# A change to a kernel

A Trainium2 kernel in Tile. Each change is traced through the code before it is run; then its result is given, and at the end why.

## The inputs

From the reference program:

~~~python
kernel_name = 'mk_xattn_ffn_d1_seqx_r2_7bd3d2'
~~~

The reference program's inputs, by name, type and shape:

~~~text
x: float32 [4, 1024, 1024]
ctx_2048: float32 [4, 1024, 1024]
mask_BxS2_ik0: int32 [4, 1024]
L0_xattn_Wq: float32 [1024, 1024]
L0_xattn_bq: float32 [1024]
L0_xattn_Wk: float32 [1024, 1024]
L0_xattn_bk: float32 [1024]
L0_xattn_Wv: float32 [1024, 1024]
L0_xattn_bv: float32 [1024]
L0_xattn_Wo: float32 [1024, 1024]
L0_xattn_bo: float32 [1024]
L0_xattn_ln_gamma: float32 [1024]
L0_xattn_ln_beta: float32 [1024]
L0_xattn_residual_scale: float32 []
L0_ffn_gate_weight: float32 [64, 1024]
L0_ffn_w_gate: float32 [64, 1024, 384]
L0_ffn_w_up: float32 [64, 1024, 384]
L0_ffn_w_down: float32 [64, 384, 1024]
~~~

## The kernel

This version passes the check below. Parts that the changes do not touch are left out, as marked.

~~~python
import numpy as np
import concourse.bass as bass
import concourse.tile as tile
from concourse import mybir
from concourse.masks import make_identity
F32 = mybir.dt.float32
F16 = mybir.dt.float16
I32 = mybir.dt.int32
U32 = mybir.dt.uint32
AF = mybir.ActivationFunctionType
ALU = mybir.AluOpType
AX = mybir.AxisListType
PSUM = bass.MemoryType.PSUM
P = 128
B, S, H = 4, 1024, 1024
NTOK = B * S
KC = H // P
NH, HD = 16, 64
# ... lines 19 to 27 stand in the diff
EM50 = float(np.exp(np.float32(-50.0)))
class Ctx:
    pass
def constants(tc, g, a, pool):
# ... lines 32 to 38 left out
    g.idf = pool.tile([P, P], F32, name="idf")
    make_identity(nc, g.idf)
    g.iota_e = pool.tile([P, NE], F32, name="iota_e")
# ... lines 42 to 56 stand in the diff
        nc.scalar.dma_start(out=l[NE * CAP:].rearrange("(p r) c -> p (r c)", p=1), in_=z[0:1, :2 * P])
def phase1(tc, g, a, fast):
    nc = tc.nc
    nch = 2 if fast else 8
    nq = 1024 if fast else 512
    ntk = nch * P
    tk0 = S - ntk
    nqt = nq // P
    kb = min(ntk, 512)
    nunit = NTOK // nq
    nmask = S - ntk
    fl = "f" if fast else "g"
# ... lines 69 to 75 stand in the diff
        def row16(name):
            return rp.tile([P, 2 * H], F16, tag="row16", name=name, bufs=3)
        def pj(name, dt=F32):
            return pp.tile([P, 512], dt, tag="pj", name=name, bufs=2)
        def split_weight(name, src, scratch, u):
            w2 = rp.tile([P, 2 * H], F16, tag="w2", name=name, bufs=11)
            if u == 0:
                wr = row32("wr")
# ... lines 84 to 87 left out
            else:
                nc.sync.dma_start(out=w2, in_=scratch)
            return w2
        def ln1(r0):
# ... lines 92 to 98 stand in the diff
        nc.vector.tensor_scalar(bqk, bqk, WS, None, ALU.mult)
        mi = cp.tile([P, B, KC], I32, name="mi")
        nc.scalar.dma_start(out=mi, in_=a["maskT"])
        emx = cp.tile([P, B, KC], F32, name="emx")
# ... lines 103 to 106 left out
        bet = cp.tile([P, H], F32, name="bet")
# ... lines 108 to 112 left out
        def late_constants():
# ... lines 114 to 119 left out
            nc.vector.tensor_scalar(rsc, rs, 1.0 / (WS * WS), None, ALU.mult)
            gt = row32("gt")[:, :KC * NE]
            nc.scalar.dma_start(out=gt, in_=a["gateT"].rearrange("p k e -> p (k e)"))
# ... lines 123 to 135 stand in the diff
                cr = row32("cr").rearrange("p (k t) -> p k t", t=ntk)
                nc.sync.dma_start(out=cr, in_=a["ctxT"][b, :, k:k + kg, tk0:])
                nc.scalar.copy(cTh[:, k:k + kg], cr)
# ... lines 139 to 145 stand in the diff
                xT.append(xt)
            sch = None
            if fast:
                sc = sp.tile([P, KC], F32, tag="sc", name="sc")
                for k in range(KC):
                    cr = row32("cm")
# ... lines 152 to 159 left out
        def projections(i, w2, ui):
            hp = i % KC
            cTh, cTl, xT, sch = ui
            wh = {j: w2[j][:, 0] for j in w2}
            wl = {j: w2[j][:, 1] for j in w2}
            kh = [bp.tile([P, ntk], F16, tag=f"kh{h}", name=f"kh{h}", bufs=2 if fast else 1) for h in range(2)]
            kl = [bp.tile([P, ntk], F16, tag=f"kl{h}", name=f"kl{h}", bufs=2 if fast else 1) for h in range(2)]
            v = bp.tile([P, nch, 2, HD + 1], F32, tag="v", name="v", bufs=2 if fast else 1)
            qs = [bp.tile([P, nq], F16, tag="qs", name=f"qs{h}", bufs=4 if fast else 2) for h in range(2)]
            svb = sp.tile([P, 2, HD + 1], F32, tag="svb", name="svb", bufs=2) if fast else None
# ... lines 170 to 228 left out
        def attention(i, ops, cx):
# ... lines 230 to 244 left out
            def pv(h):
                for q0 in range(0, nqt, 4):
                    ps = pp.tile([P, 4, P], F32, tag="pv", name="pv", bufs=2)
# ... lines 248 to 250 left out
                    cr = bp.tile([P, 4, HD + 1], F32, tag="cr", name="cr", bufs=2)
# ... lines 252 to 258 left out
                    ch = cx[q0 // 4][:, :, o0:o0 + HD]
# ... lines 260 to 262 left out
        def oproj(u, cx, wo):
            st = {}
            def A(t):
# ... lines 266 to 277 left out
                st[t] = d
            def Bs(t):
                d = st[t]
                r0 = u * nq + t * P
# ... lines 282 to 293 stand in the diff
                st[t] = x2T
            def C(t):
                x2T = st.pop(t)
                ps = pj("psg")
                n = 0
                for k in range(KC):
# ... lines 300 to 306 stand in the diff
                    if 0 <= t < nqt:
                        (main if i < nqt else tail).append(lambda f=f, t=t: f(t))
            return main, tail
# ... lines 310 to 315 left out
        ops, pieces = projections(0, w, ui)
# ... lines 317 to 321 left out
        for i in range(nidx):
            u, hp = divmod(i, KC)
            if hp == 0:
                cx = [rp.tile([P, 4, 2 * H], F16, tag="cx", name=f"cx{u}_{j}", bufs=nqt // 4) for j in range(nqt // 4)]
            att = attention(i, ops, cx)
            pieces = []
            if i + 1 < nidx:
                if hp == KC - 1:
                    ui = unit_inputs(u + 1)
                ops, pieces = projections(i + 1, w, ui)
            if hp == KC - 1:
                wo = [split_weight(f"wo{j}", a["woT"][j], a["wos"][j], u) for j in range(KC)]
# ... lines 334 to 341 left out
            if u + 1 < nunit and hp < KC - 1:
                for t in range(hp * nqt // (KC - 1), (hp + 1) * nqt // (KC - 1)):
                    ln1((u + 1) * nq + t * P)
            if hp == KC - 1:
                main, pend = oproj(u, cx, wo)
                for f in main:
# ... lines 348 to 382 stand in the diff
        def ln1(r0):
# ... lines 384 to 390 stand in the diff
        nc.vector.tensor_scalar(bqk, bqk, WS, None, ALU.mult)
        mi = cp.tile([P, B, KC], I32, name="mi")
        nc.scalar.dma_start(out=mi, in_=a["maskT"])
# ... lines 394 to 398 left out
        bet = cp.tile([P, H], F32, name="bet")
        rbo = cp.tile([P, H], F32, name="rbo")
        rs = cp.tile([P, 1], F32, name="rs")
# ... lines 402 to 410 stand in the diff
            nc.scalar.dma_start(out=rbo, in_=a["bo"].partition_broadcast(P))
            nc.scalar.dma_start(out=rs, in_=a["rs"].partition_broadcast(P))
            nc.vector.tensor_scalar(rs, rs, 0.0, 0.3, ALU.max, ALU.min)
            nc.vector.tensor_scalar(rbo, rbo, rs, None, ALU.mult)
            nc.vector.tensor_scalar(rsc, rs, 1.0 / (WS * WS), None, ALU.mult)
            gt = row32("gt")[:, :KC * NE]
            nc.scalar.dma_start(out=gt, in_=a["gateT"].rearrange("p k e -> p (k e)"))
# ... lines 418 to 424 stand in the diff
            nc.sync.dma_start(out=cr, in_=a["ctxT"][b, :, ks, TK0:])
            nc.scalar.copy(cth[:, ks], cr)
            nc.vector.tensor_tensor(ctl[:, ks], cr, cth[:, ks], ALU.subtract)
        csum = {}
        def context_sum(b, k):
# ... lines 430 to 438 stand in the diff
                nc.vector.tensor_tensor(sch[:, 1], sc, sch[:, 0], ALU.subtract)
                csum[b] = sch
        def halves(h):
# ... lines 442 to 449 stand in the diff
            def pk():
                ps = pj("psk")
# ... lines 452 to 463 left out
            def pv():
# ... lines 465 to 476 left out
            def masked():
# ... lines 478 to 486 left out
                nc.tensor.matmul(ps[:, P:2 * P], lhsT=sv.to_broadcast([P, P]), rhs=g.idf, start=True, stop=True)
                nc.gpsimd.memset(svb[:, :, HD:HD + 1], TK0 * EM50)
                nc.vector.tensor_scalar(svb[:, :, :HD], ps[:, P:2 * P].rearrange("p (h d) -> p h d", h=2), EM50, None, ALU.mult)
# ... lines 490 to 508 stand in the diff
                nc.scalar.activation(qs[h][hs, :], ps[hs, :], AF.Identity, bias=bb)
                nc.vector.scalar_tensor_tensor(qs[h][ot, :], ps[hs, :], bb, qs[h][hs, :], ALU.add, ALU.subtract)
            return qs
# ... lines 512 to 548 stand in the diff
            cT, d = st[u, t]
            hs = slice(hf * 512, hf * 512 + 512)
            ps = pp.tile([P, 512], F32, tag="po", name="pso", bufs=2)
            n = 0
            for hp in range(KC):
                for (kk, o) in ((hp, 0), (hp, H), (KC + hp, 0)):
                    nc.tensor.matmul(ps, lhsT=cT[:, kk], rhs=wo[hp][:, o + hf * 512:o + hf * 512 + 512], start=n == 0, stop=n == 3 * KC - 1)
                    n += 1
# ... lines 557 to 575 stand in the diff
            st[u, t] = x2T
        def gates(u, t):
            x2T = st.pop((u, t))
            ps = pj("psg")
            n = 0
            for k in range(KC):
# ... lines 582 to 636 stand in the diff
                for k in ((0, 1), (2, 3), (4, 5), (6, 7))[hp // 2] if hp % 2 else ():
                    at(i, context_sum, b + 1, k)
            if i + 2 < NI:
                wq[i + 2] = load_weight((i + 2) % KC, 0, i + 2 < KC)
# ... lines 641 to 647 stand in the diff
            if hp == KC - 1 and u + 1 < NU:
                turn_inputs(u + 1)
            late = slots.pop(i, [])
            early = [x for x in late if x[0] in (turn_context, project_out)]
            late = [x for x in late if x not in early]
# ... lines 653 to 659 left out
            qk(i, 1, q.pop(i))
            for f, args in early:
                f(*args)
            pv(i, 1, cx)
            if hp == KC - 1:
                nextq()
            for j in range(max(len(kp), len(late))):
# ... lines 667 to 746 stand in the diff
    NR = NE * CAP // P
    g.ids = pool.tile([P, NG * P], I32, name="ids")
    g.wts = pool.tile([P, NG * P], F32, name="wts")
# ... lines 750 to 752 left out
    with tc.tile_pool(name="tb", bufs=1) as tp, tc.tile_pool(name="tbp", bufs=2, space=PSUM) as pp:
        def small(name, n, dt=F32):
            return tp.tile([P, n], dt, name=name)
        def ceil_div(dst, src, add, mul, shift, n, name):
            ti = small(name, n, I32)
            V.tensor_scalar(ti, src, float(add), float(mul), ALU.add, ALU.mult)
            V.tensor_scalar(ti, ti, shift, None, ALU.logical_shift_right)
            V.tensor_copy(dst, ti)
        nb = small("nb", NE)
# ... lines 762 to 767 left out
        excl = small("excl", NE)
        V.tensor_tensor(excl, incl, nb, ALU.subtract)
        tot = incl[:, NE - 1:NE]
# ... lines 771 to 785 stand in the diff
        def b3(t):
            return t.unsqueeze(1).to_broadcast([P, NG, NE])
# ... lines 788 to 799 left out
        base = small("base", NG)
# ... lines 801 to 810 left out
        fl = small("fl", NG)
# ... lines 812 to 820 left out
        for gi in range(NG):
            acc = None
            for i in range(NL):
                gt = tp.tile([P, P, 2], F32, tag=f"gt{i}", name=f"gt{i}", bufs=2)
                nc.gpsimd.indirect_dma_start(out=gt.rearrange("p r c -> p (r c)"), out_offset=None, in_=a[f"lst{i}"].rearrange("(n r) c -> n (r c)", r=P), in_offset=bass.IndirectOffsetOnAxis(ap=rowi[:, gi:gi + 1], axis=0))
                if acc is None:
                    acc = gt
# ... lines 828 to 836 left out
class Sem:
# ... lines 838 to 840 left out
    def inc(self, inst, k=1):
        inst.then_inc(self.s, k)
        self.n += k
        return self.n
# ... lines 845 to 851 stand in the diff
    with tc.tile_pool(name=f"e{p0}", bufs=1) as wp, \
            tc.tile_pool(name=f"q{p0}", bufs=1, space=PSUM) as pp:
        def ring(n, shape, dt, name, pool=wp):
# ... lines 855 to 862 stand in the diff
        hb = ring(2, [P, FI], F32, "h")
        hh = ring(2, [P, 2 * FI], F16, "hh")
        hT = ring(3, [P, 2 * FC, P], F16, "hT")
        yo = ring(2, [P, H], F32, "yo")
        junk = wp.tile([P, nchunk // 2 + 2], F32, name="junk")
        pg = ring(2, [P, FI], F32, "pg", pp)
        pu = ring(2, [P, FI], F32, "pu", pp)
        py = ring(2, [P, H], F32, "py", pp)
# ... lines 871 to 879 stand in the diff
            if key in done:
                sem, n = done[key]
                eng.wait_ge(sem.s, n)
        def mark(key, sem, inst, k=1):
            done[key] = (sem, sem.inc(inst, k))
        def flag(eng, q):
            return eng.value_load(g.freg[0:1, q:q + 1], min_val=0, max_val=1)
# ... lines 887 to 897 stand in the diff
            mark(("raw", i), s_r[i % NRAW], inst, 16)
        def hi(i):
# ... lines 900 to 908 stand in the diff
            with nc.Else():
                mark(("hi", i), s_hi, ACT.copy(spot(i), junk[0:1, nchunk // 2 + 1:]))
        def lo(i):
# ... lines 912 to 919 stand in the diff
            with nc.Else():
                mark(("lo", i), s_lo, DVE.memset(spot(nchunk + i), 0.0))
# ... lines 922 to 926 left out
        def xturn(p):
            need(SP, ("xg", p))
            need(SP, ("g1", p - 3))
            mark(("xT", p), s_x[p % 3], SP.dma_start_transpose(out=xT[p % 3], in_=xg[p % 2]), 16)
        def gemm1(p):
# ... lines 932 to 945 stand in the diff
            t = p % 2
            need(ACT, ("g1", p))
            need(ACT, ("hl", p - 2))
# ... lines 949 to 957 left out
            need(SP, ("g2", p - 3))
            mark(("hT", p), s_t[p % 3], SP.dma_start_transpose(out=hT[p % 3], in_=hh[t]), 16)
        def gemm2(p):
# ... lines 961 to 974 stand in the diff
            t = p % 2
            need(ACT, ("g2", p))
            need(ACT, ("acc", p - 2))
            mark(("y", p), s_y, ACT.activation(yo[t], py[t], AF.Copy, scale=g.wts[:, p:p + 1]))
            need(POOL, ("y", p))
            need(POOL, ("acc", p - 1))
# ... lines 981 to 988 stand in the diff
                if ok(p - SK - 1):
# ... lines 990 to 1005 stand in the diff
            for sem in s_g + s_x + s_r + s_t + s_a + [s_hi, s_lo]:
                SP.wait_ge(sem.s, sem.n)
INS = ["x", "ctxT", "maskT", "wqkv", "woT", "bqkv", "bv", "bo", "gamma", "beta", "rs", "gateT", "wexp"]
# ... lines 1009 to 1011 left out
def program(tc, a):
    nc = tc.nc
    g = Ctx()
    with tc.tile_pool(name="cst", bufs=1) as pool:
        constants(tc, g, a, pool)
        with tc.tile_pool(name="mk", bufs=1) as mp, tc.tile_pool(name="mkp", bufs=1, space=PSUM) as mpp:
# ... lines 1018 to 1030 left out
        early = nc.values_load(g.mreg[0:1, 0:1], min_val=0, max_val=P)
# ... lines 1032 to 1035 left out
        with tc.tile_pool(name="tab", bufs=1) as tab:
# ... lines 1037 to 1049 left out
    a["acc"] = nc.dram_tensor("out_acc", (NROW, H), F32, kind="ExternalOutput").ap()
# ... lines 1051 to 1079 left out
~~~

## The check

Each version is built for the chip and then run in the instruction-level simulator with its race detector on. The run must end, and the outputs must be finite and agree with the reference within bounds. A version can fail by a data race, a semaphore race, a deadlock, NaN or inf, wrong values, a read of memory that it has not written, or a refusal by the build. The simulator fills memory that was never written with NaN and refuses most reads of bytes that still belong to an earlier tile. Tile gives a tile its slot at its first write; tiles of one tag take their slots in the order in which the code first writes them, while other ready work may be reordered; a deadlock over slots is found when the kernel is built. The race detector takes semaphore waits and drains, with what follows from them, as order. Queue order serves between TensorE's matmuls and transposes, except in the row-tile case below; on another engine it does not order a compute instruction's write after an earlier compute instruction's read, whatever the distance. It also counts as data races, when nothing orders them, two engines on one PSUM bank and 32-partition quadrant, reads included; two matmuls from different row tiles of one tiling mode into one bank and quadrant; and two Pool instructions in which different Q7 cores both read or both write the same 16 partitions, the cores being counted from each operand's start partition. A wait on an engine's compute instruction covers its earlier compute instructions. Most reads of SBUF or PSUM bytes last written under another tensor's name are refused, padding included.

## Change 1, to the kernel above

~~~diff
--- before.py
+++ after.py
@@ -19,9 +19,13 @@
 NE, TOPK, FI = 64, 8, 384
 FC = FI // P
 CAP = NTOK
-NL = 4
+NL = 3
 DUMMY = NTOK
 NROW = NTOK + P
+CW = KC * FI
+NPOS = 3 * 107
+NMAIN = 3 * 96
+NG = 3
 EPS = 1e-5
 WS = 64.0
 E50 = float(np.exp(np.float32(50.0)))
@@ -42,15 +46,36 @@
     nc.gpsimd.iota(g.iota_e, pattern=[[1, NE]], base=0, channel_multiplier=0, allow_small_or_imprecise_dtypes=True)
     g.iota_p = pool.tile([P, 1], F32, name="iota_p")
     nc.gpsimd.iota(g.iota_p, pattern=[[0, 1]], base=0, channel_multiplier=1, allow_small_or_imprecise_dtypes=True)
+    pos = pool.tile([P, NG], F32, name="pos")
+    nc.gpsimd.iota(pos, pattern=[[P, NG]], base=0, channel_multiplier=1, allow_small_or_imprecise_dtypes=True)
+    q = pool.tile([P, NG], F32, name="posq")
+    qi = pool.tile([P, NG], I32, name="posi")
+    g.j0 = pool.tile([P, NG], F32, name="j0")
+    g.j2 = pool.tile([P, NG], F32, name="j2")
+    g.ip = pool.tile([P, NG], F32, name="ip")
+    g.iv = pool.tile([P, NG], F32, name="iv")
+    nc.vector.tensor_scalar(q, pos, -3.0, 0.0, ALU.add, ALU.max)
+    nc.vector.tensor_scalar(qi, q, 21846.0, None, ALU.mult)
+    nc.vector.tensor_scalar(qi, qi, 16, None, ALU.logical_shift_right)
+    nc.vector.tensor_copy(g.ip, qi)
+    nc.vector.scalar_tensor_tensor(q, g.ip, -3.0, q, ALU.mult, ALU.add)
+    nc.vector.tensor_scalar(g.j0, q, 0.0, None, ALU.is_equal)
+    nc.vector.tensor_scalar(g.j2, q, 2.0, None, ALU.is_equal)
+    nc.vector.scalar_tensor_tensor(g.ip, g.j0, 3.0, g.ip, ALU.mult, ALU.add)
+    nc.vector.tensor_tensor(g.ip, g.ip, pos, ALU.min)
+    nc.vector.scalar_tensor_tensor(g.iv, g.j0, -3.0, g.ip, ALU.mult, ALU.add)
+    nc.vector.tensor_scalar(g.iv, g.iv, 1.0, None, ALU.add)
+    g.W0 = [pool.tile([P, 3 * CW], F16, name=f"W0{x}") for x in range(2)]
     g.carry = pool.tile([P, NE], F32, name="carry")
     nc.vector.tensor_scalar(g.carry, g.iota_e, float(CAP), None, ALU.mult)
-def prefill(tc, a, pool, nb):
+def prefill(tc, a, pool, nb, i):
     nc = tc.nc
     z = pool.tile([P, H], F32, tag="row32", name="z", bufs=nb)
     nc.gpsimd.memset(z, 0.0)
-    nc.scalar.dma_start(out=a["acc"][NTOK:NROW, :], in_=z)
-    nc.scalar.dma_start(out=a["x2h"][NTOK:NROW, :], in_=z.bitcast(F16))
-    for i in range(NL):
+    if i == NL:
+        nc.scalar.dma_start(out=a["acc"][NTOK:NROW, :], in_=z)
+        nc.scalar.dma_start(out=a["x2h"][NTOK:NROW, :], in_=z.bitcast(F16))
+    else:
         l = a[f"lst{i}"]
         l4 = l[:NE * CAP].rearrange("(p n r) c -> p n (r c)", p=P, r=H // 2)
         nc.scalar.dma_start(out=l4, in_=z.unsqueeze(1).to_broadcast([P, NE * CAP // P // (H // 2), H]))
@@ -69,7 +94,7 @@
     with tc.tile_pool(name="c1" + fl, bufs=1) as cp, \
             tc.tile_pool(name="b1" + fl, bufs=2) as bp, \
             tc.tile_pool(name="r1" + fl, bufs=1) as rp, \
-            tc.tile_pool(name="s1" + fl, bufs=3) as sp, \
+            tc.tile_pool(name="s1" + fl, bufs=2) as sp, \
             tc.tile_pool(name="ps1" + fl, bufs=2, space=PSUM) as pp:
         def row32(name):
             return rp.tile([P, H], F32, tag="row32", name=name, bufs=5)
@@ -92,7 +117,7 @@
             x = row32("x")
             nc.sync.dma_start(out=x, in_=a["x"][r0:r0 + P, :])
             xh = row16("xh")
-            layernorm(nc, sp, x, xh, nc.gpsimd)
+            drive(layernorm(nc, sp, x, xh, nc.gpsimd))
             nc.scalar.dma_start(out=a["xs"][r0:r0 + P, :], in_=xh)
         bqk = cp.tile([P, 3, KC], F32, name="bqk")
         nc.scalar.dma_start(out=bqk, in_=a["bqkv"])
@@ -123,13 +148,14 @@
             gt3 = gt.rearrange("p (k e) -> p k e", e=NE)
             nc.vector.tensor_scalar(gth, gt3, WS, None, ALU.mult)
             nc.vector.scalar_tensor_tensor(gtl, gt3, WS, gth, ALU.mult, ALU.subtract)
-            prefill(tc, a, rp, 5)
+            for i in range(NL + 1):
+                prefill(tc, a, rp, 5, i)
         def load_weights(i):
             u, hp = divmod(i, KC)
             return {j: split_weight(f"w2_{j}", a["wqkv"][hp, j], a["w2s"][hp, j], u).rearrange("p (a k c) -> p a k c", a=2, c=P) for j in (1, 2, 0)}
         def unit_inputs(u):
             b = u * nq // S
-            cTh = rp.tile([P, KC, ntk], F16, tag="cTh", name="cTh")
+            cTh = g.W0[1][:, :KC * ntk].rearrange("p (k t) -> p k t", k=KC)
             cTl = rp.tile([P, KC, ntk], F16, tag="cTl", name="cTl")
             kg = H // ntk
             for k in range(0, KC, kg):
@@ -139,7 +165,7 @@
                 nc.vector.tensor_tensor(cTl[:, k:k + kg], cr, cTh[:, k:k + kg], ALU.subtract)
             xT = []
             for i in range(nqt // 4):
-                xt = rp.tile([P, 4, 2 * KC, P], F16, tag="xT", name=f"xT{u}_{i}", bufs=nqt // 4)
+                xt = g.W0[0][:, :8 * H].rearrange("p (t k c) -> p t k c", t=4, c=P)
                 for t in range(4):
                     r0 = u * nq + (i * 4 + t) * P
                     nc.sync.dma_start_transpose(out=xt[:, t], in_=a["xs"][r0:r0 + P, :])
@@ -282,12 +308,12 @@
                 x = row32("xr")
                 nc.sync.dma_start(out=x, in_=a["x"][r0:r0 + P, :])
                 nc.gpsimd.tensor_tensor(x, x, bet, ALU.add)
-                mv = moments(nc, sp, d)
+                mv = run(moments(nc, sp, d))
                 nc.vector.scalar_tensor_tensor(d, d, mv[:, 0:1], gam, ALU.subtract, ALU.mult)
                 nc.vector.scalar_tensor_tensor(d, d, mv[:, 1:2], x, ALU.mult, ALU.add)
                 nc.scalar.dma_start(out=a["acc"][r0:r0 + P, :], in_=d)
                 xh = row16("x2")
-                layernorm(nc, sp, d, xh, nc.vector)
+                drive(layernorm(nc, sp, d, xh, nc.vector))
                 nc.scalar.dma_start(out=a["x2h"][r0:r0 + P, :], in_=xh)
                 x2T = row16("x2T").rearrange("p (k t) -> p k t", t=P)
                 nc.sync.dma_start_transpose(out=x2T, in_=xh)
@@ -300,7 +326,7 @@
                     for (kk, gg) in ((k, gth), (KC + k, gth), (k, gtl)):
                         nc.tensor.matmul(ps[:, :NE], lhsT=x2T[:, kk, :], rhs=gg[:, k], start=n == 0, stop=n == 3 * KC - 1)
                         n += 1
-                route(tc, g, a, sp, pj, ps, u * nq + t * P, sp.tile([P, 8, NE], F32, tag="eq", name="eq", bufs=1))
+                drive(route(tc, g, a, sp, pj, ps, u * nq + t * P, sp.tile([P, 8, NE], F32, tag="eq", name="eq", bufs=1)))
             main, tail = [], []
             for i in range(nqt + 2):
                 for f, t in ((A, i), (Bs, i - 1), (C, i - 2)):
@@ -348,35 +374,55 @@
                     f()
         for f in pend:
             f()
+        for j in range(3 * CW // H):
+            preload(tc, g, a, j, row32("wr"))()
 def phase1_fast(tc, g, a):
     nc = tc.nc
     NQ = 512
     NT = NQ // P
+    units = [(u * NQ, NQ) for u in range((NTOK - 512) // NQ)]
+    for nq in [512]:
+        units.append((units[-1][0] + units[-1][1], nq))
     NCH = 2
     NTK = NCH * P
     TK0 = S - NTK
-    NU = NTOK // NQ
+    NU = len(units)
     UB = S // NQ
     with tc.tile_pool(name="c1", bufs=1) as cp, \
             tc.tile_pool(name="r1", bufs=1) as rp, \
             tc.tile_pool(name="s1", bufs=2) as sp, \
             tc.tile_pool(name="ps1", bufs=2, space=PSUM) as pp:
+        wo = [cp.tile([P, 2 * H], F16, name=f"wo{j}") for j in range(KC)]
+        cth = cp.tile([P, KC, NTK], F16, name="cth")
+        ctl = cp.tile([P, KC, NTK], F16, name="ctl")
         def row32(name):
             return rp.tile([P, H], F32, tag="row32", name=name, bufs=4)
         def row16(name):
             return rp.tile([P, 2 * H], F16, tag="row16", name=name, bufs=3)
         def pj(name):
             return pp.tile([P, 512], F32, tag="pj", name=name, bufs=2)
-        def split(w2, src):
-            wr = row32("wr")
+        def split(w2, src, eng, wr=None):
+            if wr is None:
+                wr = row32("wr")
             nc.sync.dma_start(out=wr, in_=src)
             nc.scalar.activation(w2[:, :H], wr, AF.Copy, scale=WS)
-            nc.vector.scalar_tensor_tensor(w2[:, H:], wr, WS, w2[:, :H], ALU.mult, ALU.subtract)
-        def load_weight(hp, j, first):
-            w2 = rp.tile([P, 2 * H], F16, tag="wq" if j == 0 else "wkv", name=f"w{j}", bufs=2 if j == 0 else 3)
+            if eng is nc.gpsimd:
+                nc.scalar.activation(wr, wr, AF.Copy, scale=WS)
+                eng.tensor_tensor(w2[:, H:], wr, w2[:, :H], ALU.subtract)
+            else:
+                eng.scalar_tensor_tensor(w2[:, H:], wr, WS, w2[:, :H], ALU.mult, ALU.subtract)
+        spare = list(wo)
+        def early32(name):
+            spare.append(spare.pop(0))
+            return spare[-1].bitcast(F32)
+        NI = NU * KC
+        def load_weight(hp, j, first, w2=None, save=1):
+            if w2 is None:
+                w2 = rp.tile([P, 2 * H], F16, tag="wq" if j == 0 else "wkv", name=f"w{j}", bufs=2 if j == 0 else 3)
             if first:
-                split(w2, a["wqkv"][hp, j])
-                nc.scalar.dma_start(out=a["w2s"][hp, j], in_=w2)
+                split(w2, a["wqkv"][hp, j], nc.gpsimd if j == 2 and (hp % 2 or save == 1) else nc.vector, early32("we") if save == 2 else None)
+                if first == save:
+                    nc.scalar.dma_start(out=a["w2s"][hp, j], in_=w2)
             else:
                 nc.sync.dma_start(out=w2, in_=a["w2s"][hp, j])
             return w2.rearrange("p (a k c) -> p a k c", a=2, c=P)
@@ -384,7 +430,7 @@
             x = row32("x")
             nc.sync.dma_start(out=x, in_=a["x"][r0:r0 + P, :])
             xh = row16("xh")
-            layernorm(nc, sp, x, xh, nc.gpsimd)
+            drive(layernorm(nc, sp, x, xh, nc.gpsimd))
             nc.scalar.dma_start(out=a["xs"][r0:r0 + P, :], in_=xh)
         bqk = cp.tile([P, 3, KC], F32, name="bqk")
         nc.scalar.dma_start(out=bqk, in_=a["bqkv"])
@@ -402,9 +448,6 @@
         rsc = cp.tile([P, 1], F32, name="rsc")
         gth = cp.tile([P, KC, NE], F16, name="gth")
         gtl = cp.tile([P, KC, NE], F16, name="gtl")
-        wo = [cp.tile([P, 2 * H], F16, name=f"wo{j}") for j in range(KC)]
-        cth = cp.tile([P, KC, NTK], F16, name="cth")
-        ctl = cp.tile([P, KC, NTK], F16, name="ctl")
         def late_constants():
             nc.scalar.dma_start(out=gam, in_=a["gamma"].partition_broadcast(P))
             nc.scalar.dma_start(out=bet, in_=a["beta"].partition_broadcast(P))
@@ -418,7 +461,6 @@
             gt3 = gt.rearrange("p (k e) -> p k e", e=NE)
             nc.vector.tensor_scalar(gth, gt3, WS, None, ALU.mult)
             nc.vector.scalar_tensor_tensor(gtl, gt3, WS, gth, ALU.mult, ALU.subtract)
-            prefill(tc, a, rp, 4)
         def context(b, kk):
             cr = row32("cr").rearrange("p (k t) -> p k t", t=NTK)
             ks = slice(kk, kk + H // NTK)
@@ -430,9 +472,12 @@
             if k == 0:
                 csum[b] = sp.tile([P, KC], F32, tag="sc", name="sc")
             sc = csum[b]
-            cr = row32("cm")
+            cr = early32("cm") if b == 0 else row32("cm")
             nc.sync.dma_start(out=cr[:, :TK0], in_=a["ctxT"][b, :, k, :TK0])
-            nc.vector.tensor_reduce(sc[:, k:k + 1], cr[:, :TK0], AX.X, ALU.add)
+            if k % 2:
+                nc.scalar.activation(cr[:, :TK0], cr[:, :TK0], AF.Copy, accum_out=sc[:, k:k + 1])
+            else:
+                nc.vector.tensor_reduce(sc[:, k:k + 1], cr[:, :TK0], AX.X, ALU.add)
             if k == KC - 1:
                 sch = sp.tile([P, 2, KC], F16, tag="sch", name="sch")
                 nc.vector.tensor_copy(sch[:, 0], sc)
@@ -442,8 +487,8 @@
             return slice(64 * h, 64 * h + 64), slice(64 - 64 * h, 128 - 64 * h)
         kv = {}
         def keys_values(b, hp, wk, wv):
-            kh = [rp.tile([P, NTK], F16, tag=f"kh{h}", name=f"kh{h}", bufs=KC) for h in range(2)]
-            kl = [rp.tile([P, NTK], F16, tag=f"kl{h}", name=f"kl{h}", bufs=KC) for h in range(2)]
+            kk = g.W0[1][:, hp * 4 * NTK:(hp + 1) * 4 * NTK].rearrange("p (x t) -> p x t", x=4)
+            kh, kl = [kk[:, 0], kk[:, 1]], [kk[:, 2], kk[:, 3]]
             v = rp.tile([P, NCH, 2, HD + 1], F32, tag="v", name="v", bufs=KC)
             svb = rp.tile([P, 2, HD + 1], F32, tag="svb", name="svb", bufs=KC)
             kv[b, hp] = kh, kl, v, svb
@@ -490,19 +535,23 @@
             return [pk, pv, masked]
         xT = {}
         def turn_inputs(u):
-            xT[u] = rp.tile([P, NT, 2 * KC, P], F16, tag="xT", name="xT", bufs=1)
-            for t in range(NT):
-                r0 = u * NQ + t * P
+            xT[u] = g.W0[0][:, :NT * 2 * H].rearrange("p (t k c) -> p t k c", t=NT, c=P)
+            s0, nq = units[u]
+            for t in range(nq // P):
+                r0 = s0 + t * P
                 nc.sync.dma_start_transpose(out=xT[u][:, t], in_=a["xs"][r0:r0 + P, :])
         def queries(i, wq):
             u, hp = divmod(i, KC)
-            ps = pj("psq")
+            nq = units[u][1]
+            nt = nq // P
+            ps = pj("psq")[:, :nq]
             n = 0
             for k in range(KC):
                 for (w, kk) in ((0, k), (0, KC + k), (1, k)):
-                    nc.tensor.matmul(ps, lhsT=wq[:, w, k], rhs=xT[u][:, :, kk, :], start=n == 0, stop=n == 3 * KC - 1)
+                    nc.tensor.matmul(ps, lhsT=wq[:, w, k], rhs=xT[u][:, :nt, kk, :], start=n == 0, stop=n == 3 * KC - 1)
                     n += 1
-            qs = [rp.tile([P, NQ], F16, tag="qs", name=f"qs{h}", bufs=4) for h in range(2)]
+            q0 = NT * 2 * H
+            qs = [g.W0[i % 2][:, q0 + h * NQ:q0 + h * NQ + nq] for h in range(2)]
             for h in range(2):
                 hs, ot = halves(h)
                 bb = bqk[hs, 0, hp:hp + 1]
@@ -512,37 +561,46 @@
         pes = {}
         def qk(i, h, qs):
             u, hp = divmod(i, KC)
-            b = u // UB
+            s0, nq = units[u]
+            b = s0 // S
             kh, kl, v, svb = kv[b, hp]
             pes[h] = []
             for c in range(NCH):
-                s = pp.tile([P, NQ], F32, tag="s", name="s", bufs=2)
+                s = pp.tile([P, NQ], F32, tag="s", name="s", bufs=2)[:, :nq]
                 for j, kk in enumerate((kh, kl)):
                     nc.tensor.matmul(s, lhsT=kk[h][:, c * P:(c + 1) * P], rhs=qs[h], start=j == 0, stop=j == 1)
-                p = rp.tile([P, NQ], F32, tag="pe", name="pe", bufs=2 * NCH)
+                p = rp.tile([P, NQ], F32, tag="pe", name="pe", bufs=2 * NCH)[:, :nq]
                 pes[h].append(p)
                 nc.scalar.activation(p, s, AF.Exp, scale=0.125 / (WS * WS))
                 nc.vector.tensor_scalar(p, p, EM50, emx[:, b, TK0 // P + c:TK0 // P + c + 1], ALU.max, ALU.min)
         def pv(i, h, cx):
             u, hp = divmod(i, KC)
-            kh, kl, v, svb = kv[u // UB, hp]
-            ps = pp.tile([P, NT, P], F32, tag="pv", name="pv", bufs=2)
-            for t in range(NT):
+            s0, nq = units[u]
+            nt = nq // P
+            kh, kl, v, svb = kv[s0 // S, hp]
+            ps = pp.tile([P, NT, P], F32, tag="pv", name="pv", bufs=2)[:, :nt]
+            for t in range(nt):
                 for c in range(NCH):
                     nc.tensor.matmul(ps[:, t, :HD + 1], lhsT=pes[h][c][:, t * P:(t + 1) * P], rhs=v[:, c, h], start=c == 0, stop=c == NCH - 1)
-            cr = rp.tile([P, NT, HD + 1], F32, tag="crow", name="crow", bufs=2)
-            nc.vector.tensor_tensor(cr, ps[:, :, :HD + 1], svb[:, h].unsqueeze(1).to_broadcast([P, NT, HD + 1]), ALU.add)
+            cr = rp.tile([P, NT, HD + 1], F32, tag="crow", name="crow", bufs=2)[:, :nt]
+            nc.vector.tensor_tensor(cr, ps[:, :, :HD + 1], svb[:, h].unsqueeze(1).to_broadcast([P, nt, HD + 1]), ALU.add)
             nc.vector.reciprocal(cr[:, :, HD:], cr[:, :, HD:])
-            nc.vector.tensor_tensor(cr[:, :, :HD], cr[:, :, :HD], cr[:, :, HD:].to_broadcast([P, NT, HD]), ALU.mult)
+            nc.vector.tensor_tensor(cr[:, :, :HD], cr[:, :, :HD], cr[:, :, HD:].to_broadcast([P, nt, HD]), ALU.mult)
             o0 = hp * P + h * HD
-            ch = cx[:, :, o0:o0 + HD]
+            ch = cx[:, :nt, o0:o0 + HD]
             nc.scalar.copy(ch, cr[:, :, :HD])
-            nc.gpsimd.tensor_tensor(cx[:, :, H + o0:H + o0 + HD], cr[:, :, :HD], ch, ALU.subtract)
-        st = {}
+            eng = nc.vector if i == NI - 1 else nc.gpsimd
+            eng.tensor_tensor(cx[:, :nt, H + o0:H + o0 + HD], cr[:, :, :HD], ch, ALU.subtract)
+        st, xres = {}, {}
         def turn_context(u, t, cx):
             cT = rp.tile([P, 2 * KC, P], F16, tag="cT", name="cT", bufs=2)
             nc.sync.dma_start_transpose(out=cT, in_=cx[:, t])
             st[u, t] = cT
+            x = rp.tile([P, 2 * H], F16, tag="wq", name="xr", bufs=2).bitcast(F32) if u == NU - 1 else row32("xr")
+            r0 = units[u][0] + t * P
+            nc.sync.dma_start(out=x, in_=a["x"][r0:r0 + P, :])
+            nc.gpsimd.tensor_tensor(x, x, bet, ALU.add)
+            xres[u, t] = x
         def project_out(u, t, hf):
             if hf == 0:
                 st[u, t] = (st[u, t], row32("d"))
@@ -557,19 +615,19 @@
             nc.vector.scalar_tensor_tensor(d[:, hs], ps, rsc, rbo[:, hs], ALU.mult, ALU.add)
         def add_delta(u, t):
             d = st[u, t][1]
-            r0 = u * NQ + t * P
-            x = row32("xr")
-            nc.sync.dma_start(out=x, in_=a["x"][r0:r0 + P, :])
-            nc.gpsimd.tensor_tensor(x, x, bet, ALU.add)
-            mv = moments(nc, sp, d)
+            r0 = units[u][0] + t * P
+            x = xres.pop((u, t))
+            mv = yield from moments(nc, sp, d)
             nc.vector.scalar_tensor_tensor(d, d, mv[:, 0:1], gam, ALU.subtract, ALU.mult)
+            yield
             nc.vector.scalar_tensor_tensor(d, d, mv[:, 1:2], x, ALU.mult, ALU.add)
+            yield
             nc.scalar.dma_start(out=a["acc"][r0:r0 + P, :], in_=d)
             st[u, t] = d
         def ln2(u, t):
-            r0 = u * NQ + t * P
+            r0 = units[u][0] + t * P
             xh = row16("x2")
-            layernorm(nc, sp, st[u, t], xh, nc.gpsimd)
+            yield from layernorm(nc, sp, st[u, t], xh, nc.vector if u == NU - 1 else nc.gpsimd)
             nc.scalar.dma_start(out=a["x2h"][r0:r0 + P, :], in_=xh)
             x2T = row16("x2T").rearrange("p (k t) -> p k t", t=P)
             nc.sync.dma_start_transpose(out=x2T, in_=xh)
@@ -582,55 +640,64 @@
                 for (kk, gg) in ((k, gth), (KC + k, gth), (k, gtl)):
                     nc.tensor.matmul(ps[:, :NE], lhsT=x2T[:, kk, :], rhs=gg[:, k], start=n == 0, stop=n == 3 * KC - 1)
                     n += 1
-            route(tc, g, a, sp, pj, ps, u * NQ + t * P, rp.tile([P, NQ], F32, tag="pe", name="eq", bufs=2 * NCH).rearrange("p (k e) -> p k e", e=NE))
+            yield from route(tc, g, a, sp, pj, ps, units[u][0] + t * P, rp.tile([P, NQ], F32, tag="pe", name="eq", bufs=2 * NCH).rearrange("p (k e) -> p k e", e=NE))
+        w, wq, q = {}, {}, {}
+        ev = rp.tile([P, NT, 2 * H], F16, tag="cx", name="ev", bufs=2)
+        def early_weights(hp):
+            for j in (1, 2):
+                w[hp, j] = load_weight(hp, j, True, ev[:, hp % NT] if j == 2 else None, 2)
         ln1(0)
-        w = {}
-        for j in (1, 2):
-            w[0, j] = load_weight(0, j, True)
-        ln1(P)
+        early_weights(0)
         context(0, 0)
         context(0, H // NTK)
+        ln1(P)
+        early_weights(1)
         ln1(2 * P)
-        for k in range(KC // 2):
-            context_sum(0, k)
         ln1(3 * P)
-        for k in range(KC // 2, KC):
-            context_sum(0, k)
-        turn_inputs(0)
-        wq = {0: load_weight(0, 0, True)}
+        held = []
         for hp in range(KC):
-            for f in keys_values(0, hp, w[hp, 1], w[hp, 2]):
+            pieces = keys_values(0, hp, w[hp, 1], w[hp, 2])
+            for f in pieces[:2]:
                 f()
-            if hp + 1 < KC:
-                for j in (1, 2):
-                    w[hp + 1, j] = load_weight(hp + 1, j, True)
+            for k in range(3 * hp, min(3 * hp + 3, KC)):
+                context_sum(0, k)
+            held.append(pieces[2])
+            while held and hp >= 2:
+                held.pop(0)()
+            if 1 < hp + 2 < KC:
+                early_weights(hp + 2)
             if hp == 3:
-                q = {0: queries(0, wq.pop(0))}
+                wq[0] = load_weight(0, 0, True)
+                turn_inputs(0)
+            if hp == 6:
+                q[0] = queries(0, wq.pop(0))
                 wq[1] = load_weight(1, 0, True)
         late_constants()
         slots = {}
         def at(i, f, *args):
             slots.setdefault(i, []).append((f, args))
-        NI = NU * KC
         for i in range(NI):
             u, hp = divmod(i, KC)
-            b, ub = divmod(u, UB)
+            b = units[u][0] // S
+            ub = u - b * UB
             if hp == 0:
                 cx = rp.tile([P, NT, 2 * H], F16, tag="cx", name="cx", bufs=2)
-            if hp % 2 == 0 and u > 0:
+            if hp % 2 == 0 and 0 < u and hp // 2 < units[u - 1][1] // P:
                 at(i, turn_context, u - 1, hp // 2, cxp)
             if hp == KC - 1:
-                for t in range(NT):
+                for t in range(units[u][1] // P):
                     k = i + 1 + 2 * t
                     at(k + 1, project_out, u, t, 0)
                     at(k + 2, project_out, u, t, 1)
                     at(k + 2, add_delta, u, t)
                     at(k + 3, ln2, u, t)
                     at(k + 5, gates, u, t)
+            if 0 <= i - 9 <= NL:
+                at(i, prefill, tc, a, rp, 4, i - 9)
             if u == 0:
-                at(i, lambda j: split(wo[j], a["woT"][j]), hp)
-            if u + 1 < NU and hp in (0, 2, 3, 5):
-                at(i, ln1, (u + 1) * NQ + (0, 2, 3, 5).index(hp) * P)
+                at(i, lambda j: split(wo[j], a["woT"][j], nc.gpsimd), hp)
+            if u + 1 < NU and hp in (0, 1, 3, 4)[:units[u + 1][1] // P]:
+                at(i, ln1, units[u + 1][0] + (0, 1, 3, 4).index(hp) * P)
             if ub == 0 and b + 1 < B:
                 if hp in (1, 2):
                     at(i, context, b + 1, (hp - 1) * H // NTK)
@@ -641,7 +708,7 @@
             kp = []
             if ub == 1 and b + 1 < B:
                 for j in (1, 2):
-                    w[hp, j] = load_weight(hp, j, False)
+                    w[hp, j] = load_weight(hp, j, b == 0)
             if i > KC and ((i - 1) // KC) % UB == 1 and (i - 1) // KC // UB + 1 < B:
                 pb, php = (i - 1) // KC // UB + 1, (i - 1) % KC
                 kp = keys_values(pb, php, w[php, 1], w[php, 2])
@@ -667,80 +734,144 @@
                 if j < len(kp):
                     kp[j]()
                 if j < len(late):
-                    late[j][0](*late[j][1])
+                    f, args = late[j]
+                    r = f(*args)
+                    if r is not None:
+                        drive(r)
             if hp == KC - 1:
                 cxp = cx
-        for t in range(NT):
-            at(NI + 2 * t, turn_context, NU - 1, t, cxp)
+        for t in range(units[NU - 1][1] // P):
+            at(NI if t < 2 else NI + 2 * t - 1, turn_context, NU - 1, t, cxp)
+        cx = rp.tile([P, NT, 2 * H], F16, tag="cx", name="cx", bufs=2)
+        rest = []
+        def early(j):
+            if j < NT:
+                wr = cx[:, j].bitcast(F32)
+            elif j < NT + 3:
+                wr = rp.tile([P, 2 * H], F16, tag="wkv", name="wr", bufs=3).bitcast(F32)
+            else:
+                wr = row32("wr")
+            rest.append(preload(tc, g, a, j, wr))
+        for j in range(3 * CW // H):
+            at(NI + 3 + j // 2 if j < NT + 3 else NI + 100, early, j)
         for i in sorted(slots):
+            chains = []
             for f, args in sorted(slots[i], key=lambda x: x[0] is not turn_context):
-                f(*args)
+                r = f(*args)
+                if r is not None:
+                    chains.append(r)
+            drive(*chains)
+        for f in rest:
+            f()
+def preload(tc, g, a, j, wr):
+    nc = tc.nc
+    d = slice(j * H, j * H + H)
+    nc.sync.dma_start(out=wr, in_=a["wexp"][0, :, j * H // CW, j * H % CW:j * H % CW + H])
+    def split():
+        nc.scalar.activation(g.W0[0][:, d], wr, AF.Copy, scale=WS)
+        nc.vector.scalar_tensor_tensor(g.W0[1][:, d], wr, WS, g.W0[0][:, d], ALU.mult, ALU.subtract)
+    return split
+def run(chain):
+    while True:
+        try:
+            next(chain)
+        except StopIteration as e:
+            return e.value
+def drive(*chains):
+    chains = list(chains)
+    while chains:
+        chains = [c for c in chains if next(c, c) is not c]
 def moments(nc, sp, x):
     st = sp.tile([P, 2, 6], F32, tag="st", name="st")
     nc.vector.bn_stats(st[:, 0], x[:, :512])
+    yield
     nc.vector.bn_stats(st[:, 1], x[:, 512:])
+    yield
     mv = sp.tile([P, 2], F32, tag="mv", name="mv")
     nc.vector.bn_aggr(mv, st.rearrange("p a b -> p (a b)"))
-    rstd(nc, sp, mv[:, 1:2])
+    yield
+    yield from rstd(nc, sp, mv[:, 1:2])
     return mv
 def rstd(nc, sp, v):
     nc.vector.tensor_scalar(v, v, EPS, None, ALU.add)
+    yield
     y = sp.tile([P, 1], F32, tag="ry", name="ry")
     t = sp.tile([P, 1], F32, tag="rt", name="rt")
     yi = y.bitcast(I32)
     nc.vector.tensor_scalar(yi, v.bitcast(I32), 1, None, ALU.logical_shift_right)
+    yield
     nc.vector.tensor_scalar(yi, yi, -1.0, float(0x5f3759df), ALU.mult, ALU.add)
+    yield
     for i in range(3):
         nc.vector.scalar_tensor_tensor(t, v, y, y, ALU.mult, ALU.mult)
+        yield
         nc.vector.tensor_scalar(t, t, -0.5, 1.5, ALU.mult, ALU.add)
+        yield
         nc.vector.tensor_tensor(y if i < 2 else v, y, t, ALU.mult)
+        yield
 def layernorm(nc, sp, x, xh, eng):
-    mv = moments(nc, sp, x)
+    mv = yield from moments(nc, sp, x)
     nc.vector.tensor_scalar(x, x, mv[:, 0:1], mv[:, 1:2], ALU.subtract, ALU.mult)
+    yield
     nc.scalar.copy(xh[:, :H], x)
     eng.tensor_tensor(xh[:, H:], x, xh[:, :H], ALU.subtract)
+    yield
 def route(tc, g, a, sp, pj, ps, r0, eq):
     nc = tc.nc
     lg = sp.tile([P, NE], F32, tag="lg", name="lg")
     nc.scalar.copy(lg, ps[:, :NE])
     m8 = sp.tile([P, 8], F32, tag="m8", name="m8")
     nc.vector.max(m8, lg)
+    yield
     i8 = sp.tile([P, 8], U32, tag="i8", name="i8")
     nc.vector.max_index(i8, m8, lg)
+    yield
     i8f = sp.tile([P, 8], F32, tag="i8f", name="i8f")
     nc.vector.tensor_copy(i8f, i8)
+    yield
     nm = sp.tile([P, 1], F32, tag="nm", name="nm")
     nc.vector.tensor_scalar(nm, m8[:, 0:1], -1.0 / WS, None, ALU.mult)
+    yield
     ew = sp.tile([P, 8], F32, tag="ew", name="ew")
     es = sp.tile([P, 1], F32, tag="es", name="es")
     nc.scalar.activation(ew, m8, AF.Exp, bias=nm, scale=1.0 / WS, accum_out=es)
     nc.vector.tensor_tensor(eq, g.iota_e.unsqueeze(1).to_broadcast([P, 8, NE]), i8f.unsqueeze(2).to_broadcast([P, 8, NE]), ALU.is_equal)
+    yield
     oh = sp.tile([P, NE], F16, tag="oh", name="oh")
     nc.vector.tensor_scalar(oh, lg, m8[:, 7:8], None, ALU.is_ge)
+    yield
     pr = pj("psr")
     nc.tensor.matmul(pr[:, :NE], lhsT=g.tri, rhs=oh, start=True, stop=True)
     nc.tensor.matmul(pr[:, NE:2 * NE], lhsT=g.ones, rhs=oh, start=True, stop=True)
     pos = sp.tile([P, NE], F32, tag="pos", name="pos")
     nc.vector.tensor_tensor(pos, pr[:, :NE], g.carry, ALU.add)
+    yield
     nc.vector.tensor_tensor(g.carry, pr[:, NE:2 * NE], g.carry, ALU.add)
+    yield
     nc.vector.tensor_tensor(eq, eq, pos.unsqueeze(1).to_broadcast([P, 8, NE]), ALU.mult)
+    yield
     pf = sp.tile([P, 8], F32, tag="pf", name="pf")
     nc.vector.tensor_reduce(pf, eq, AX.X, ALU.add)
+    yield
     pi = sp.tile([P, 8], I32, tag="pi", name="pi")
     nc.vector.tensor_copy(pi, pf)
+    yield
     pair = sp.tile([P, 8, 2], F32, tag="pair", name="pair")
     pm = sp.tile([P, 8], I32, tag="pm", name="pm")
     nc.vector.tensor_scalar(pm, pi, P - 1, None, ALU.bitwise_and)
+    yield
     nc.vector.tensor_copy(pf, pm)
+    yield
     nc.vector.scalar_tensor_tensor(pair[:, :, 0], pf, -1.0, g.iota_p.to_broadcast([P, 8]), ALU.mult, ALU.add)
+    yield
     nc.vector.tensor_scalar(pair[:, :, 0], pair[:, :, 0], float(r0 - DUMMY), None, ALU.add)
+    yield
     nc.vector.reciprocal(es, es)
+    yield
     nc.vector.tensor_scalar(pair[:, :, 1], ew, es, None, ALU.mult)
+    yield
     for j in range(8):
         nc.gpsimd.indirect_dma_start(out=a[f"lst{j % NL}"], out_offset=bass.IndirectOffsetOnAxis(ap=pi[:, j:j + 1], axis=0), in_=pair[:, j, :], in_offset=None)
-NPOS = 3 * 107
-NMAIN = 3 * 96
-NG = 3
 def tables(tc, g, a, pool):
     nc = tc.nc
     V = nc.vector
@@ -771,15 +902,15 @@
         V.tensor_copy(g.treg, tot[0:1])
         ln = small("ln", 1)
         ceil_div(ln, tot, 2, 21846, 16, 1, "lni")
-        pos = small("pos", NG)
-        nc.gpsimd.iota(pos, pattern=[[P, NG]], base=0, channel_multiplier=1, allow_small_or_imprecise_dtypes=True)
-        ip = small("ip", NG)
-        ceil_div(ip, pos, 0, 21846, 16, NG, "ipi")
         s = small("s", NG)
-        V.scalar_tensor_tensor(s, ip, -3.0, pos, ALU.mult, ALU.add)
-        V.scalar_tensor_tensor(s, s, ln, ip, ALU.mult, ALU.add)
+        V.tensor_scalar(s, g.j0, -1.0, 1.0, ALU.mult, ALU.add)
+        l2 = small("l2", 1)
+        V.tensor_scalar(l2, ln, 2.0, None, ALU.add)
+        V.scalar_tensor_tensor(s, s, l2, g.ip, ALU.mult, ALU.add)
+        V.tensor_scalar(l2, ln, -1.0, None, ALU.add)
+        V.scalar_tensor_tensor(s, g.j2, l2, s, ALU.mult, ALU.add)
         val = small("val", NG)
-        V.tensor_scalar(val, ip, ln, None, ALU.is_lt)
+        V.tensor_scalar(val, g.iv, ln, None, ALU.is_lt)
         v2 = small("v2", NG)
         V.tensor_scalar(v2, s, tot, None, ALU.is_lt)
         V.tensor_tensor(val, val, v2, ALU.mult)
@@ -845,7 +976,6 @@
 def experts(tc, g, a, p0, p1):
     nc = tc.nc
     PE, ACT, DVE, SP, POOL = nc.tensor, nc.scalar, nc.vector, nc.sync, nc.gpsimd
-    CW = KC * FI
     NRAW = 4
     SK = 2
     nchunk = 3 * (p1 - p0)
@@ -855,8 +985,7 @@
             return [pool.tile(shape, dt, name=f"{name}{j}") for j in range(n)]
         def sems(n, name):
             return [Sem(tc, f"{name}{j}_{p0}") for j in range(n)]
-        Wh = [ring(3, [P, CW], F16, f"Wh{j}") for j in range(3)]
-        Wl = [ring(3, [P, CW], F16, f"Wl{j}") for j in range(3)]
+        Wh, Wl = ([[g.W0[x][:, c * CW:(c + 1) * CW] for c in range(3)]] + [ring(3, [P, CW], F16, f"W{x}{j}") for j in (1, 2)] for x in range(2))
         raw = ring(NRAW, [P, CW], F32, "raw")
         xg = ring(2, [P, 2 * H], F16, "xg")
         xT = ring(3, [P, 2 * KC, P], F16, "xT")
@@ -871,9 +1000,20 @@
         nc.vector.memset(junk[0:1, nchunk // 2 + 1:], 0.0)
         s_g, s_x, s_r, s_t, s_a = sems(2, "g"), sems(3, "x"), sems(NRAW, "r"), sems(3, "t"), sems(2, "a")
         s_hi, s_lo, s_1, s_si, s_h, s_hh, s_hl, s_2, s_y = (sems(1, n)[0] for n in ("hi", "lo", "one", "si", "h", "hh", "hl", "two", "y"))
-        order = []
-        for p in range(p0 - 2, p1 + 1):
-            order += [(q, c) for q, c in ((p + 2, 0), (p + 2, 1), (p, 2)) if p0 <= q < p1]
+        seq = {p: 0 if p < 3 else p % 3 for p in range(p0, p1)}
+        last, prev = {}, {}
+        for p in range(p0, p1):
+            prev[p] = last.get(seq[p])
+            last[seq[p]] = p
+        chunks = {}
+        for q in range(p0, p1):
+            up = q - 2 if prev[q] is None else max(q - 2, prev[q] + 0.5)
+            down = q if prev[q] is None else prev[q] + SK + 1
+            for c, p in ((0, up), (1, up), (2, down)):
+                chunks.setdefault(p, []).append((q, c))
+        for p in chunks:
+            chunks[p].sort(key=lambda x: (x[1] // 2, x))
+        order = [qc for p in sorted(chunks) for qc in chunks[p]]
         idx = {qc: i for i, qc in enumerate(order)}
         done = {}
         def need(eng, key):
@@ -887,11 +1027,13 @@
         def spot(n):
             r = 32 * (n % 4)
             return junk[r:r + 1, n // 4:n // 4 + 1]
+        def cond(q):
+            return q == 0 or prev[q] is not None
         def load(i):
             q, c = order[i]
             need(SP, ("lo", i - NRAW))
             kw = {}
-            if q >= p0 + 3:
+            if cond(q):
                 kw = dict(cond=flag(SP, q), cond_hint=False)
             ev = SP.value_load(g.ereg[0:1, q:q + 1], min_val=0, max_val=NE - 1)
             inst = SP.dma_start(out=raw[i % NRAW], in_=a["wexp"][bass.ds(ev, 1), :, c, :].rearrange("a p d -> (a p) d"), **kw)
@@ -900,9 +1042,9 @@
             q, c = order[i]
             def work():
                 need(ACT, ("raw", i))
-                need(ACT, (("g1", "g2")[c // 2], q - 3))
-                return ACT.activation(Wh[q % 3][c], raw[i % NRAW], AF.Copy, scale=WS)
-            if q < p0 + 3:
+                need(ACT, (("g1", "g2")[c // 2], prev[q]))
+                return ACT.activation(Wh[seq[q]][c], raw[i % NRAW], AF.Copy, scale=WS)
+            if not cond(q):
                 return mark(("hi", i), s_hi, work())
             with nc.If(flag(ACT, q) > 0):
                 work().then_inc(s_hi.s, 1)
@@ -912,8 +1054,8 @@
             q, c = order[i]
             def work():
                 need(DVE, ("hi", i))
-                return DVE.scalar_tensor_tensor(Wl[q % 3][c], raw[i % NRAW], WS, Wh[q % 3][c], ALU.mult, ALU.subtract)
-            if q < p0 + 3:
+                return DVE.scalar_tensor_tensor(Wl[seq[q]][c], raw[i % NRAW], WS, Wh[seq[q]][c], ALU.mult, ALU.subtract)
+            if not cond(q):
                 return mark(("lo", i), s_lo, work())
             with nc.If(flag(DVE, q) > 0):
                 work().then_inc(s_lo.s, 1)
@@ -932,14 +1074,14 @@
             need(PE, ("lo", idx[p, 1]))
             need(PE, ("xT", p))
             need(PE, ("h", p - 2))
-            j, t = p % 3, p % 2
+            j, t = seq[p], p % 2
             wh = [Wh[j][c].rearrange("p (k i) -> p k i", i=FI) for c in range(2)]
             wl = [Wl[j][c].rearrange("p (k i) -> p k i", i=FI) for c in range(2)]
             n = 0
             for k in range(KC):
                 for kk, w in ((k, wh), (k, wl), (KC + k, wh)):
                     for c, ps in ((0, pg), (1, pu)):
-                        inst = PE.matmul(ps[t], lhsT=xT[j][:, kk], rhs=w[c][:, k], start=n == 0, stop=n == 3 * KC - 1)
+                        inst = PE.matmul(ps[t], lhsT=xT[p % 3][:, kk], rhs=w[c][:, k], start=n == 0, stop=n == 3 * KC - 1)
                     n += 1
             mark(("g1", p), s_1, inst)
         def gate(p):
@@ -961,14 +1103,14 @@
             need(PE, ("lo", idx[p, 2]))
             need(PE, ("hT", p))
             need(PE, ("y", p - 2))
-            j = p % 3
+            j = seq[p]
             wh = Wh[j][2].rearrange("p (k i) -> p k i", i=H)
             wl = Wl[j][2].rearrange("p (k i) -> p k i", i=H)
             n = 0
             for k in range(FC):
                 for kk, w in ((k, wh), (k, wl), (FC + k, wh)):
                     for c in range(2):
-                        inst = PE.matmul(py[p % 2][:, c * 512:c * 512 + 512], lhsT=hT[j][:, kk], rhs=w[:, k, c * 512:c * 512 + 512], start=n == 0, stop=n == 3 * FC - 1)
+                        inst = PE.matmul(py[p % 2][:, c * 512:c * 512 + 512], lhsT=hT[p % 3][:, kk], rhs=w[:, k, c * 512:c * 512 + 512], start=n == 0, stop=n == 3 * FC - 1)
                     n += 1
             mark(("g2", p), s_2, inst)
         def emit(p):
@@ -981,8 +1123,16 @@
             mark(("acc", p), s_a[t], POOL.indirect_dma_start(out=a["acc"], out_offset=off(p), in_=yo[t], in_offset=None, compute_op=ALU.add), 16)
         def ok(p):
             return p0 <= p < p1
+        count = [0, 0]
+        def weights(p):
+            for qc in chunks.get(p, ()):
+                while count[0] < min(count[1] + NRAW, nchunk):
+                    load(count[0])
+                    count[0] += 1
+                hi(count[1])
+                lo(count[1])
+                count[1] += 1
         with tc.tile_critical():
-            nl = ns = 0
             for p in range(p0 - 3, p1 + SK + 1):
                 if ok(p + 3):
                     gather(p + 3)
@@ -990,16 +1140,10 @@
                     emit(p - SK - 1)
                 if ok(p + 2):
                     xturn(p + 2)
-                for qc in ((p + 2, 0), (p + 2, 1), (p, 2)):
-                    if qc in idx:
-                        while nl < min(ns + NRAW, nchunk):
-                            load(nl)
-                            nl += 1
-                        hi(ns)
-                        lo(ns)
-                        ns += 1
+                weights(p)
                 if ok(p):
                     gemm1(p)
+                    weights(p + 0.5)
                     gate(p)
                 if ok(p - SK):
                     gemm2(p - SK)
~~~

### Trace

1. Hunks in order.
- Constants: `NL` 4→3. `CW`, `NPOS`, `NMAIN`, `NG` move up. New tables `g.j0`, `g.j2`, `g.ip`, `g.iv`. New persistent `g.W0`, two tiles [P, 9216] F16.
- `prefill` is split by index `i`.
- `phase1`: `sp` bufs 3→2, `cTh` and `xt` become views of `g.W0`, the helpers become generators, and `preload` runs at the end.
- `phase1_fast`: `units`, early weight staging in `wo` and `ev`, engine choices, kh/kl/xT/qs in `g.W0`, `xres`, a deferred masked piece, new slot times, and preload staging in `cx`, `wkv` and `row32`.
- Helpers: yields, `run`, `drive`.
- `tables`: new formula for `s` and `val`.
- `experts`: three chains `seq`/`prev`, chunk order, `cond`, and `Wh`/`Wl` entry 0 in `g.W0`.

2. Space. `g.W0` costs 2·9216·2 = 36864 bytes per partition. The fast phase drops kh/kl (4·8·512 = 16384), qs (4·1024 = 4096) and xT (16384), together 36864. `experts` drops three [P, 3072] F16 tiles each from `Wh` and `Wl`, 6·6144 = 36864. The general phase drops 32768 for nch=8 and also one copy of every `sp` tag without its own bufs. The rest of the growth is small.

3. View bounds in `g.W0`. xT takes columns 0..8191 of W0[0]. kh/kl of hp=7 take 7168..8191 of W0[1]. With `q0 = NT * 2 * H` = 8192, qs[1] ends at 8192+1024 = 9216. Do xT or keys get overwritten while live? `turn_inputs(u + 1)` is issued at hp=7. By then the queries of item 8u+7 have already been formed, since `qk` consumes them from `q`. Keys for `php=(i-1)%KC` are written at item i, after the qk of item i-1. qs alternates `W0[i % 2]`, so the next item's queries use the other tile. Tile records accesses on these tiles, so the WAR edges exist.

4. Early weights. `w[hp,2]` sits in `ev[:, hp % NT]`. hp=0 stages weight 2 into slot 2, and hp=1 stages weight 3 into slot 3. At hp=2 the held masked pieces 0, 1, 2 run before weight 4 overwrites slot 0. Does `masked` find its context sum? Sums 0–2 run at hp=0, 3–5 at hp=1 and 6–7 at hp=2, so `csum[0] = sch` exists before the pop. The body of `masked` is partly left out. Tag wkv has 3 slots: weights 0, 1 and 2 fill them, and weight 3 needs the release of weight 0's key matrix after `pk`.

5. Saved weights. Early loads use save=2 and `first == save` is False, so nothing is stored. At b=0, ub=1 the call passes first=True, save=1, which splits again and stores w2s. Only u=3 and later read w2s for j=1 and 2. For j=0 the items 0..7 store. No read precedes its write.

6. `early32` hands out F32 bitcasts of `wo`. These are [P,1024] F32 under the same tensor name and are written by DMA before each read. Final `wo` writes come at items 0..7. The Pool split uses only SBUF operands and a `tensor_tensor`, after ACT scales `wr`. The odd context sums use ACT `accum_out`, the form that `route` already uses without zeroing its target.

7. Slot cycles. For the last unit, xr uses tag wq with 2 slots. t=0 and 1 are taken at NI. t=2 at NI+3 follows add_delta(0) at NI+2, and t=3 at NI+5 follows add_delta(1) at NI+4. cT: project_out(0,1) at NI+2 frees a slot before NI+3, and project_out(1,1) at NI+4 frees one before NI+5. row32 at k+3 holds d_t, xr_{t+1} and d_{t+1}, leaving one slot for passing tiles. The final `cx` tile needs the unit-6 tile, whose last transpose came at item 62. Nothing waits on a later tile of its own tag.

8. Generators. `next(c, c) is not c` removes a chain at its end and keeps it at a yielded None. At odd tail slots `ln2(t+1)` and `gates(t)` interleave. Their `sp` tags are disjoint, and x2T of t was set two slots before. In the loop `add_delta` is driven when called. It is never left undriven.

9. `prefill` runs for indices 0..3 at items 9..12. The first `gates` comes at 8+5 = 13, so no scatter precedes its clear. Three lists still receive all eight j.

10. Position tables. pos 0,1,2,3,6,… give s = 0,1,2,3,4,…. pos 4+3m gives ln+2+m and pos 5+3m gives 2ln+1+m. With `iv < ln`, chain 0 ends at ln+1, chain 1 at 2ln and chain 2 at 3ln-1, so every s is covered once. At ln=107 the largest position is 320, inside NPOS=321. The product 380·21846 stays below 2^24.

11. Expert schedule. q=0: up -2, down 0. q=1: 0.5 and 3. q=2: 1.5 and 4. q=3: 2.5 and 5. q=4: 2 and 4. q=6: 4 and 6. Is a wait skipped because its key is not yet in `done`? Weights of 0.5 come after `mark(("g1", 0))`. q=1's down chunk at p=3 follows gemm2(0) at p=2, and gemm2(1) comes later in p=3. For q=6, g1(3) was marked at p=3 and g2(3) at p=5. At p0=288, prev[291]=288 gives up 289 and down 291, and gemm2(288) was marked at 290. Every rewrite therefore has its g1 or g2 wait.

12. Loads. `count[0] < count[1] + NRAW` means lo(i-4) is marked before load(i). The list `order` concatenates sorted p, the order in which `weights` is called. All waits refer to earlier issued work, so no ring can close. lo(idx[p,1]) also covers chunk 0 on the same DVE stream. A rewrite of `Wh` after lo's read is ordered through lo, then gemm, then g1 or g2.

13. Preloaded weights. `cond(0)` is true, so a zero flag keeps wexp[0] in W0 and a set flag reloads it. All nine column blocks are written by ACT and DVE after the last reads of xT, qs and keys. At p0=288 the first of each chain has prev None and loads unconditionally. The computation of `freg` is left out. It must mark a change along s, and the new s advances by one along each chain as conditional loading needs.

14. PSUM tags keep their counts, and `[:, :nq]` with nq=512 changes no bank. Moving `pv`'s last subtraction to DVE uses only SBUF operands.

15. Weighing: no fault follows from the printed lines. The riskiest new access is the rewrite of W0 by `hi` for positions 1 to 3, closed by `need(ACT, (("g1", "g2")[c // 2], prev[q]))` with the 0.5 steps. The remaining doubt is the unseen flag code and `masked`. The forecast is a pass.

Verdict before the run: it passes the check (chance of passing: 75 in 100).

### Result

The version passed the check.

## Why change 1 passed

A near version was refused by the build:

~~~text
ValueError: I-243: Engine Pool is invalid for TensorScalarPtr instruction. Must be DVE. A scalar_tensor_tensor runs only on the Vector engine (DVE), and the compiler refuses the program. Use nc.vector.scalar_tensor_tensor
  line 650, in phase1_fast: early_weights(1)
  line 644, in early_weights: w[hp, j] = load_weight(hp, j, True, ev[:, hp % NT] if j == 2 else None, 2)
  line 419, in load_weight: split(w2, a["wqkv"][hp, j], nc.gpsimd if j == 2 and (hp % 2 or save == 1) else nc.vector, early32("we") if save == 2 else None)
  line 409, in split: eng.scalar_tensor_tensor(w2[:, H:], wr, WS, w2[:, :H], ALU.mult, ALU.subtract)
~~~

From that version to this one:

~~~diff
--- before.py
+++ after.py
@@ -407,5 +407,9 @@
             nc.sync.dma_start(out=wr, in_=src)
             nc.scalar.activation(w2[:, :H], wr, AF.Copy, scale=WS)
-            eng.scalar_tensor_tensor(w2[:, H:], wr, WS, w2[:, :H], ALU.mult, ALU.subtract)
+            if eng is nc.gpsimd:
+                nc.scalar.activation(wr, wr, AF.Copy, scale=WS)
+                eng.tensor_tensor(w2[:, H:], wr, w2[:, :H], ALU.subtract)
+            else:
+                eng.scalar_tensor_tensor(w2[:, H:], wr, WS, w2[:, :H], ALU.mult, ALU.subtract)
         spare = list(wo)
         def early32(name):
@@ -727,5 +731,4 @@
             if hp == KC - 1:
                 nextq()
-            chains = []
             for j in range(max(len(kp), len(late))):
                 if j < len(kp):
@@ -735,6 +738,5 @@
                     r = f(*args)
                     if r is not None:
-                        chains.append(r)
-            drive(*chains)
+                        drive(r)
             if hp == KC - 1:
                 cxp = cx
~~~

The easiest place to break was `split`, now called with an engine argument. `load_weight` passes `nc.gpsimd` for `j == 2 and (hp % 2 or save == 1)`, and the `wo` split always does. The near version sent its one `eng.scalar_tensor_tensor(w2[:, H:], wr, WS, ...)` to that engine. The build refused it at `early_weights(1)`, the first call with odd hp and j = 2: "Engine Pool is invalid for TensorScalarPtr instruction. Must be DVE". The rule comes from the message.

This version branches on `if eng is nc.gpsimd:`. ACT first writes the high half from the unscaled `wr`, then scales `wr` in place by `WS`, and Pool does only `eng.tensor_tensor(w2[:, H:], wr, w2[:, :H], ALU.subtract)`, all in SBUF. Tile tracks these accesses, so the order high half, scale, subtract holds. `WS` is 64, a power of two, so the split keeps its meaning. The DVE branch keeps the fused form.

The near run stops at the build, so it shows nothing about the other new parts, nor about the second hunk, which drives each chain when it is called instead of all together after the loop. Those rest on this version's pass: the `g.W0` views, the position tables, and the `prev` waits with the 0.5 steps.

On a chip. No chip run of this version is shown, and a pass in the simulator leaves that open.

The trace in hindsight. The forecast was right. Step 6 decided it: it saw that the Pool split uses `tensor_tensor` on SBUF operands after ACT scales `wr`, exactly where the near version was refused, though it did not name the Pool ban on the fused form. The recounts agree: 36864 bytes on both sides, largest position 320 inside 321, and up/down times 0.5/3, 1.5/4 and 2.5/5 for q = 1, 2, 3. Steps 4 and 13 rested partly on left-out lines (`masked` and the `freg` computation), and step 3 on the unseen `nextq`. The pass settles these for the inputs run; no run with other expert loads is shown.

To carry over. When a change turns an instruction's engine into a parameter, check every opcode in that helper against each engine passed in: here `scalar_tensor_tensor` must stay on the Vector engine, while Pool may take the `tensor_tensor`.
